# A change to a kernel

A Trainium2 kernel in Tile for eight cores. Each change is traced through the code before it is run; then its result is given, and at the end why.

## The inputs

From the reference program:

~~~python
kernel_name = 'mk_hybrid_d1_jaxref_r4_7e269e'
~~~

The reference program's inputs, by name, type and shape, before any split over the cores:

~~~text
L0_attn_a_x: bfloat16 [2, 2048, 256]
L0_attn_a_W_attn: bfloat16 [256, 768]
L0_attn_a_W_proj: bfloat16 [256, 256]
L0_attn_b_Wq: bfloat16 [256, 256]
L0_attn_b_bq: bfloat16 [256]
L0_attn_b_Wk: bfloat16 [256, 256]
L0_attn_b_bk: bfloat16 [256]
L0_attn_b_Wv: bfloat16 [256, 256]
L0_attn_b_bv: bfloat16 [256]
L0_attn_b_Wo: bfloat16 [256, 256]
L0_attn_b_bo: bfloat16 [256]
L0_attn_b_gamma: bfloat16 [256]
L0_attn_b_beta: bfloat16 [256]
L0_ffn_w1: bfloat16 [1024, 256]
L0_ffn_b1: bfloat16 [1024]
L0_ffn_w2: bfloat16 [256, 1024]
L0_ffn_b2: bfloat16 [256]
~~~

## The kernel

This version passes the check below.

~~~python
import numpy as np
from concourse import bass, mybir
ALU = mybir.AluOpType
ACTF = mybir.ActivationFunctionType
AX = mybir.AxisListType
BF = mybir.dt.bfloat16
F32 = mybir.dt.float32
I32 = mybir.dt.int32
ALL = [list(range(8))]
EPS = 1e-5
SAFE = 1e30
NEG = -1e30
BACKLOG = 1.2
LAG = 1
def input_shard_spec():
    every = ("core_a", "core_b", "hbm")
    group = ("core_b", "hbm")
    return {
        "L0_attn_b_Wq": (None, group),
        "L0_attn_b_Wk": (None, group),
        "L0_attn_b_Wv": (None, group),
        "L0_attn_b_bq": (group,),
        "L0_attn_b_bk": (group,),
        "L0_attn_b_bv": (group,),
        "L0_ffn_w1": (every, None),
        "L0_ffn_w2": (every, None),
    }
def _decay_table():
    nums = np.linspace(0.0, 1.0, 512 - 16 + 1, dtype=np.float32)
    vals = 1.0 - np.power(nums, np.float32(1.0 / np.e))
    vals = np.concatenate([np.ones(15, np.float32), vals]).astype(np.float32)
    dist = np.arange(640)[None, :] - np.arange(128)[:, None]
    return np.where(dist >= 0, vals[np.clip(dist, 0, 511)], 0.0)
def _bf16(a):
    import ml_dtypes
    return np.ascontiguousarray(a.astype(ml_dtypes.bfloat16))
class Layer:
    pass
def kernel(tc, ins, outs):
    nc = tc.nc
    out = outs[0]
    x = ins["L0_attn_a_x"]
    key = np.arange(128)[:, None]
    qry = np.arange(128)[None, :]
    d_decay = nc.inline_tensor(_bf16(_decay_table()), name="c_decay")
    consts = np.concatenate(
        [
            np.eye(128),
            (qry >= key).astype(np.float32),
            ((qry - key) % 32 == 0) / 1024.0,
            np.where(qry >= key, 0.0, NEG),
            np.where(key >= qry, 0.0, NEG),
        ],
        axis=1,
    )
    d_consts = nc.inline_tensor(_bf16(consts), name="c_masks")
    pads = np.isin(np.arange(128) % 32, (16, 17)).astype(np.float32)[:, None]
    d_padk = nc.inline_tensor(pads, name="c_padk")
    with (
        tc.sbuf_pool(name="const", bufs=1) as cp,
        tc.sbuf_pool(name="big", bufs=1) as bp,
        tc.sbuf_pool(name="work", bufs=3) as wp,
        tc.sbuf_pool(name="probs", bufs=6) as pp,
        tc.psum_pool(name="ps_s", bufs=3) as ps_s,
        tc.psum_pool(name="ps_acc", bufs=1) as ps_acc,
        tc.psum_pool(name="ps_m", bufs=1) as ps_m,
    ):
        free_s = [True]
        mbank = ps_m.tile([128, 2, 256], F32, name="mbank")
        turn = [0]
        def mtile(shape, dt, name):
            if free_s[0]:
                return ps_s.tile(shape, dt, name=name, tag="s")
            turn[0] ^= 1
            a = mbank[0 : shape[0], turn[0], :]
            if dt is BF:
                a = a.bitcast(BF)
            a = a[:, 0 : int(np.prod(shape[1:]))]
            if len(shape) == 2:
                return a
            names = "abc"[: len(shape) - 1]
            return a.rearrange(
                f"p ({' '.join(names)}) -> p {' '.join(names)}",
                **{k: v for k, v in zip(names, shape[1:])},
            )
        pid = nc.sync.partition_id()
        x_own = cp.tile([128, 4, 256], BF, name="x_own")
        xsrc = [
            x[b].rearrange("(j c t) d -> c t j d", j=4, c=8)[bass.ds(pid, 1)].rearrange(
                "o t j d -> (o t) j d"
            )
            for b in range(2)
        ]
        for b in range(2):
            nc.sync.dma_start(
                out=x_own[64 * b : 64 * b + 64, 0, :], in_=xsrc[b][:, 0, :]
            )
        cst = cp.tile([128, 640], BF, name="cst")
        nc.scalar.dma_start(out=cst[:], in_=d_consts[:, :])
        decay2 = cp.tile([128, 512], BF, name="decay2")
        ident, tri, fold = cst[:, 0:128], cst[:, 128:256], cst[:, 256:384]
        tri2 = tri.rearrange("p (o q) -> p o q", o=1).broadcast_to([128, 2, 128])
        neg_kq, neg_qk = cst[:, 384:512], cst[:, 512:640]
        padk = cp.tile([128, 1], F32, name="padk")
        nc.scalar.dma_start(out=padk[:], in_=d_padk[:, :])
        A, B = Layer(), Layer()
        A.name, B.name = "A", "B"
        grp = pid % 4
        A.wc = cp.tile([128, 2, 3, 64], BF, name="wcA")
        wa = ins["L0_attn_a_W_attn"].rearrange("(a p) (s c) -> p a s c", p=128, s=3)
        for a in range(2):
            nc.sync.dma_start(
                out=A.wc[:, a, :, :], in_=wa[:, a, :, bass.ds(grp * 64, 64)]
            )
        for b in range(2):
            nc.sync.dma_start(
                out=x_own[64 * b : 64 * b + 64, 1:4, :], in_=xsrc[b][:, 1:4, :]
            )
        decay = cp.tile([128, 640], BF, name="decay")
        nc.scalar.dma_start(out=decay[:], in_=d_decay[:, :])
        nc.scalar.dma_start(out=decay2[:, 0:384], in_=d_decay[:, 0:384])
        nc.scalar.dma_start(out=decay2[:, 384:512], in_=d_decay[:, 0:128])
        w1s = cp.tile([128, 256], BF, name="w1s")
        nc.sync.dma_start(out=w1s[:], in_=ins["L0_ffn_w1"][:, :])
        w2s = cp.tile([128, 256], BF, name="w2s")
        for q in range(4):
            nc.sync.dma_start(
                out=w2s[32 * q : 32 * q + 32, :],
                in_=ins["L0_ffn_w2"][:, 256 * q : 256 * q + 256],
            )
        mhalf = cp.tile([128, 4], F32, name="mhalf")
        onesden = cp.tile([128, 32], BF, name="onesden")
        ones = cp.tile([128, 128], BF, name="ones")
        chk = cp.tile([128, 8], F32, name="chk")
        brow = cp.tile([128, 1536], BF, name="brow")
        yt = cp.tile([128, 16, 32], BF, name="yt")
        for L in (A, B):
            L.wqk = cp.tile([128, 2, 2, 4, 32], BF, name="wqk" + L.name)
            L.bias = cp.tile([128, 2], F32, name="bias" + L.name)
            L.qT = bp.tile([128, 2048], BF, name="qT" + L.name)
            L.kT = bp.tile([128, 2048], BF, name="kT" + L.name)
            L.v = bp.tile([128, 16, 4, 32], BF, name="v" + L.name)
            L.wo = cp.tile([128, 4, 256], BF, name="wo" + L.name)
        def cleared():
            nc.vector.memset(mhalf[:], -0.5)
            nc.gpsimd.memset(brow[:], 0.0)
            nc.gpsimd.memset(A.wo[:], 0.0)
            nc.gpsimd.memset(B.wo[:], 0.0)
            nc.vector.memset(A.wqk[:], 0.0)
            nc.vector.memset(onesden[:, 0:16], 0.0)
            nc.vector.memset(onesden[:, 16:32], 1.0)
            nc.vector.memset(A.bias[:, 0:1], 0.0)
            nc.vector.memset(A.v[:], 0.0)
            nc.vector.memset(ones[:], 1.0)
            nc.vector.memset(B.wqk[:], 0.0)
            nc.vector.memset(yt[:], 0.0)
        def padded_weights(L):
            for s in range(2):
                nc.vector.tensor_copy(
                    L.wqk[:, :, s, :, 0:16],
                    L.wc[:, :, s, :].rearrange("p a (h i) -> p a h i", h=4),
                )
        def stats_of(xs):
            n = len(xs)
            st = wp.tile([128, 4, 6], F32, name="st", bufs=4)
            mv = wp.tile([128, 4, 2], F32, name="mv", bufs=4)
            for i, v in enumerate(xs):
                nc.vector.bn_stats(st[:, i, :], v)
                nc.vector.bn_aggr(mv[:, i, :], st[:, i, :])
            r = wp.tile([128, 4], F32, name="rstd", bufs=4)
            ve = wp.tile([128, 4], F32, name="vareps", bufs=4)
            nc.vector.tensor_scalar(ve[:, 0:n], mv[:, 0:n, 1], EPS, None, op0=ALU.add)
            nc.gpsimd.tensor_tensor(r[:, 0:n], ve[:, 0:n], mhalf[:, 0:n], op=ALU.pow)
            return mv, r
        def normed(v, mv, r, i, dt=BF):
            z = wp.tile([128, 256], dt, name="z" + ("" if dt is BF else "f"))
            nc.vector.tensor_scalar(
                z[:], v, mv[:, i, 0:1], r[:, i : i + 1], op0=ALU.subtract, op1=ALU.mult
            )
            return z
        def transposed(zs):
            pt = mtile([128, len(zs), 2, 128], BF, "pt")
            for i, z in enumerate(zs):
                for a in range(2):
                    nc.tensor.transpose(pt[:, i, a, :], z[:, a * 128 : a * 128 + 128], ident)
            return pt
        def pause(t):
            if not free_s[0]:
                yield t
        def packed(zs, pt, evac=None):
            zv = zs.rearrange("p (b g) a t -> p b g a t", b=2)
            for b in range(2):
                src = pt[:, :, 64 * b : 64 * b + 64]
                if evac == "act" or b == 1 and evac == "both":
                    nc.scalar.copy(zv[:, b, 0], src)
                else:
                    nc.vector.tensor_copy(zv[:, b, 0], src)
            for b in range(2):
                (nc.gpsimd if evac == "act" else nc.vector).tensor_copy(
                    zv[:, b, 1:4].rearrange("p g a t -> p g (a t)"),
                    zv[:, b, 0:1]
                    .rearrange("p g a t -> p g (a t)")
                    .broadcast_to([128, 3, 128]),
                )
        def send_z(xs, tag):
            n = len(xs)
            mv, r = stats_of(xs)
            zs = bp.tile([128, n, 8, 2, 64], BF, name="zs" + tag, tag=f"zs{n}{tag[0]}")
            zr = bp.tile([128, n, 2, 8, 64], BF, name="zr" + tag, tag=f"zr{n}{tag[0]}")
            yield 0.45 * n + 0.9
            z = [normed(v, mv, r, i) for i, v in enumerate(xs)]
            yield 0.35 * n + 0.2
            for i in range(n):
                yield (
                    lambda: transposed([z[i]]),
                    lambda pt: packed(zs[:, i], pt[:, 0]),
                )
            with tc.collective(replica_groups=ALL, shared_outs=[zr[:]], sems=1) as cc:
                inc = 0
                for i in range(n):
                    inc += cc.remote_dma_broadcast_einops(
                        zr[:, i],
                        zs[:, i],
                        remote_sem=cc.sems[0],
                        rearrange="R p S a t -> S p a R t",
                    )
                cc.wait_inc(cc.sems[0], inc, acquire=[zr[:]])
            return zr
        def qkv(L, zr, i, j, first=False):
            w = 512 if first else 256
            def product(s, o, ps=None):
                if ps is None:
                    ps = mtile([128, w], F32, "psqk")
                for a in range(2):
                    nc.tensor.matmul(
                        ps,
                        lhsT=L.wqk[:, a, s].rearrange("p h i -> p (h i)"),
                        rhs=zr[:, i, a, o // 64 : (o + w) // 64],
                        start=a == 0,
                        stop=a == 1,
                    )
                return ps
            def biased(s, o, ps):
                d = (L.qT, L.kT)[s][:, j * 512 + o : j * 512 + o + w]
                if s == 0 and (first or L is A and j < 3):
                    nc.scalar.activation(
                        d, ps[:], ACTF.Identity, bias=L.bias[:, s : s + 1], scale=1.0
                    )
                else:
                    nc.vector.tensor_scalar(d, ps[:], L.bias[:, s : s + 1], None, op0=ALU.add)
            def values():
                pv = mtile([128, 4, 64], F32, "psv")
                for t in range(4):
                    for a in range(2):
                        nc.tensor.matmul(
                            pv[:, t, :],
                            lhsT=zr[:, i, a, 2 * t : 2 * t + 2, :].rearrange("p r t -> p (r t)"),
                            rhs=L.wc[:, a, 2, :],
                            start=a == 0,
                            stop=a == 1,
                        )
                return pv
            def kept(pv):
                o = L.v[:, 4 * j : 4 * j + 4, :, 0:16]
                src = pv[:].rearrange("p t (h i) -> p t h i", h=4)
                if L is A:
                    nc.vector.tensor_copy(o, src)
                else:
                    nc.vector.tensor_tensor(
                        o,
                        src,
                        bv_bc[:]
                        .rearrange("p (o h i) -> p o h i", o=1, h=4)
                        .broadcast_to([128, 4, 4, 16]),
                        op=ALU.add,
                    )
            for o in range(0, 512, w):
                for s in (1, 0) if first else (0, 1):
                    yield lambda ps=None: product(s, o, ps), lambda ps: biased(s, o, ps)
            yield values, kept
        def finish(acc, y, chk):
            T = wp.tile([128, 16, 32], F32, name="T", bufs=2)
            nc.vector.transpose(T[:].rearrange("p c i -> p (c i)"), acc)
            rec = wp.tile([128, 16], F32, name="rec")
            nc.vector.reciprocal(rec[:], T[:, :, 16])
            nc.vector.tensor_tensor(
                yt[:, :, 0:16],
                T[:, :, 0:16],
                rec[:].rearrange("p (c o) -> p c o", o=1).broadcast_to([128, 16, 16]),
                op=ALU.mult,
            )
            nc.vector.transpose(y[:], yt[:].rearrange("p c i -> p (c i)"))
            both = wp.tile([128, 16], F32, name="both")
            nc.vector.scalar_tensor_tensor(
                both[:], T[:, :, 16], 1.0, rec[:], op0=ALU.mult, op1=ALU.add, accum_out=chk
            )
        class Chunk:
            def __init__(self, L, qc, chk):
                self.L, self.qc, self.chk = L, qc, chk
                self.y = bp.tile([128, 512], BF, name=f"y{L.name}{qc}")
                d = 4 * qc
                tiles = [[k] for k in range(d)] + [[d], [d + 1, d + 3], [d + 2]]
                heavy = [t for t in tiles if t[0] >= d - 4 * (L is A)]
                light = [t for t in tiles if t not in heavy]
                order = sorted(
                    [((i + 0.5) / len(light), t) for i, t in enumerate(light)]
                    + [((i + 1.0) / len(heavy), t) for i, t in enumerate(heavy)]
                )
                self.units = [Unit(self, t) for _, t in order]
                self.units[0].first = self.units[-1].last = True
                assert self.units[0].segs[0].off == 0
        class Seg:
            pass
        class Unit:
            def __init__(self, c, kts):
                self.c, self.segs, self.w = c, [], 0
                self.first = self.last = False
                q0 = 4 * c.qc
                for kt in kts:
                    g = Seg()
                    g.kt, g.pos = kt, self.w
                    g.off = max(0, kt - q0) * 128
                    g.w = 512 - g.off
                    g.diag = kt >= q0
                    g.band, g.o = 0, 0
                    if c.L is A and kt >= q0 - 4:
                        g.o = 0 if g.diag else (q0 - kt) * 128
                        g.band = g.w if g.diag else min(512, 640 - g.o)
                    self.w += g.w
                    self.segs.append(g)
                self.diag = self.segs[0].diag
                self.band = sum(g.band for g in self.segs)
                self.S, self.P, self.PD = [None, None], [None, None], [None, None]
            def scores(self):
                L, c = self.c.L, self.c
                for p in range(2):
                    self.S[p] = ps_s.tile([128, 2, 512], F32, name="S", tag="s")
                for g in self.segs:
                    for h in range(4):
                        nc.tensor.matmul(
                            self.S[h // 2][:, h % 2, g.pos : g.pos + g.w],
                            lhsT=L.kT[32 * h : 32 * h + 32, g.kt * 128 : g.kt * 128 + 128],
                            rhs=L.qT[32 * h : 32 * h + 32, c.qc * 512 + g.off : c.qc * 512 + 512],
                            start=True,
                            stop=not (g.diag and L is A),
                        )
                    if g.diag and L is A:
                        for h in range(4):
                            nc.tensor.matmul(
                                self.S[h // 2][:, h % 2, g.pos : g.pos + 128],
                                lhsT=ident,
                                rhs=neg_kq,
                                start=False,
                                stop=True,
                            )
            def exp(self, p):
                w, n = self.w, self.band
                now[0] += 0.07 + w * 2 * 0.82e-3
                P = self.P[p] = pp.tile([128, 2, 512], BF, name="P")
                nc.scalar.activation(P[:, :, 0:w], self.S[p][:, :, 0:w], ACTF.Exp, scale=0.25)
                if self.diag and self.c.L is B:
                    busy(0.07 + 0.14 * len(self.segs))
                    for g in self.segs:
                        m = P[:, :, g.pos : g.pos + 128]
                        nc.vector.tensor_tensor(m, m, tri2, op=ALU.mult)
                if n:
                    busy(0.05 + n * 2 * 0.55e-3)
                    PD = self.PD[p] = pp.tile([128, 2, 512], BF, name="PD")
                    t = decay2 if len(self.segs) == 2 else decay[:, self.segs[0].o :]
                    nc.vector.tensor_tensor(
                        PD[:, :, 0:n],
                        P[:, :, 0:n],
                        t[:, 0:n].rearrange("p (o q) -> p o q", o=1).broadcast_to([128, 2, n]),
                        op=ALU.mult,
                    )
            def weigh(self):
                L, c = self.c.L, self.c
                if self.first:
                    c.acc = ps_acc.tile([128, 512], F32, name="acc", tag="acc")
                for g in self.segs:
                    last = self.last and g is self.segs[-1]
                    for h in range(4):
                        nc.tensor.matmul(
                            c.acc[32 * h : 32 * h + 32, g.off : 512],
                            lhsT=onesden[:] if L is A else L.v[:, g.kt, h, :],
                            rhs=self.P[h // 2][:, h % 2, g.pos : g.pos + g.w],
                            start=self.first,
                            stop=last and not g.band,
                            skip_group_check=True,
                        )
                    if g.band:
                        for h in range(4):
                            nc.tensor.matmul(
                                c.acc[32 * h : 32 * h + 32, g.off : g.off + g.band],
                                lhsT=L.v[:, g.kt, h, :],
                                rhs=self.PD[h // 2][:, h % 2, g.pos : g.pos + g.band],
                                start=False,
                                stop=last,
                                skip_group_check=True,
                            )
                if self.last:
                    busy(2.1)
                    finish(c.acc[:], c.y, c.chk)
        def shift_by_max(L, qc):
            for t in range(4):
                q0 = qc * 512 + t * 128
                M = wp.tile([128, 4, 32], BF, name="M", bufs=1)
                nc.vector.memset(M[:], 0.0)
                for h in range(4):
                    nb = q0 // 512 + 1
                    mx = wp.tile([128, 4], F32, name="mx", bufs=1)
                    for kb in range(nb):
                        w = min(512, q0 + 128 - kb * 512)
                        S = mtile([128, 512], F32, "Sm")
                        nc.tensor.matmul(
                            S[:, 0:w],
                            lhsT=L.qT[32 * h : 32 * h + 32, q0 : q0 + 128],
                            rhs=L.kT[32 * h : 32 * h + 32, kb * 512 : kb * 512 + w],
                            start=True,
                            stop=True,
                        )
                        T = wp.tile([128, 512], F32, name="Tm", bufs=1)
                        if kb == nb - 1:
                            if w > 128:
                                nc.vector.tensor_copy(T[:, 0 : w - 128], S[:, 0 : w - 128])
                            nc.vector.tensor_tensor(
                                T[:, w - 128 : w], S[:, w - 128 : w], neg_qk, op=ALU.add
                            )
                        else:
                            nc.vector.tensor_copy(T[:, 0:w], S[:, 0:w])
                        nc.vector.tensor_reduce(
                            mx[:, kb : kb + 1], T[:, 0:w], axis=AX.X, op=ALU.max
                        )
                    m = wp.tile([128, 1], F32, name="m1", bufs=1)
                    nc.vector.tensor_reduce(
                        m[:], mx[:, 0:nb], axis=AX.X, op=ALU.max, negate=True
                    )
                    nc.vector.tensor_copy(M[:, h, 16:17], m[:])
                    nc.vector.tensor_tensor(
                        M[:, h, 17:18], m[:], M[:, h, 16:17], op=ALU.subtract
                    )
                ps = mtile([128, 128], F32, "psM")
                nc.tensor.matmul(
                    ps[:],
                    lhsT=M[:].rearrange("p h i -> p (h i)"),
                    rhs=ident,
                    start=True,
                    stop=True,
                )
                nc.vector.tensor_tensor(
                    L.qT[:, q0 : q0 + 128], L.qT[:, q0 : q0 + 128], ps[:], op=ALU.add
                )
        def redo(c):
            L = c.L
            shift_by_max(L, c.qc)
            acc = wp.tile([128, 512], F32, name="acc_redo", bufs=1)
            nc.vector.memset(acc[:], 0.0)
            for u in [g for u in c.units for g in u.segs]:
                w, kt = u.w, u.kt
                P = wp.tile([128, 4, 512], BF, name="P_redo", bufs=1)
                for h in range(4):
                    S = mtile([128, 512], F32, "S_redo")
                    nc.tensor.matmul(
                        S[:, 0:w],
                        lhsT=L.kT[32 * h : 32 * h + 32, kt * 128 : kt * 128 + 128],
                        rhs=L.qT[32 * h : 32 * h + 32, c.qc * 512 + u.off : c.qc * 512 + 512],
                        start=True,
                        stop=not u.diag,
                    )
                    if u.diag:
                        nc.tensor.matmul(
                            S[:, 0:128], lhsT=ident, rhs=neg_kq, start=False, stop=True
                        )
                    nc.scalar.activation(P[:, h, 0:w], S[:, 0:w], ACTF.Exp, scale=0.25)
                pv = mtile([128, 512], F32, "pv_redo")
                for h in range(4):
                    nc.tensor.matmul(
                        pv[32 * h : 32 * h + 32, 0:w],
                        lhsT=onesden[:] if L is A else L.v[:, kt, h, :],
                        rhs=P[:, h, 0:w],
                        start=True,
                        stop=not u.band,
                        skip_group_check=True,
                    )
                if u.band:
                    n = u.band
                    PD = wp.tile([128, 4, 512], BF, name="PD_redo", bufs=1)
                    nc.vector.tensor_tensor(
                        PD[:, :, 0:n],
                        P[:, :, 0:n],
                        decay[:, u.o : u.o + n]
                        .rearrange("p (o q) -> p o q", o=1)
                        .broadcast_to([128, 4, n]),
                        op=ALU.mult,
                    )
                    for h in range(4):
                        nc.tensor.matmul(
                            pv[32 * h : 32 * h + 32, 0:n],
                            lhsT=L.v[:, kt, h, :],
                            rhs=PD[:, h, 0:n],
                            start=False,
                            stop=True,
                            skip_group_check=True,
                        )
                nc.vector.tensor_tensor(
                    acc[:, u.off : 512], acc[:, u.off : 512], pv[:, 0:w], op=ALU.add
                )
            c2 = wp.tile([128, 1], F32, name="c2", bufs=1)
            finish(acc[:], c.y, c2[:])
        def send_y(chunks, tag):
            n = len(chunks)
            yr = bp.tile([128, 8, n, 64], BF, name="yr" + tag, tag=f"yr{n}")
            with tc.collective(replica_groups=ALL, shared_outs=[yr[:]], sems=1) as cc:
                inc = 0
                for i, c in enumerate(chunks):
                    inc += cc.remote_dma_broadcast_einops(
                        yr[:, :, i],
                        c.y[:].rearrange("p (s t) -> p s t", s=8),
                        remote_sem=cc.sems[0],
                        rearrange="R p S t -> S p R t",
                    )
                cc.wait_inc(cc.sems[0], inc, acquire=[yr[:]])
            return yr
        def project(L, yr, i):
            ps = mtile([128, 256], F32, "pspr")
            for b in range(2):
                o = ps[64 * b : 64 * b + 64, :]
                if L is B:
                    nc.tensor.matmul(
                        o,
                        lhsT=ones[:, 0:64],
                        rhs=brow[:, 1280:1536],
                        start=True,
                        stop=False,
                        skip_group_check=True,
                    )
                for g in range(4):
                    nc.tensor.matmul(
                        o,
                        lhsT=yr[:, 4 * b + g, i, :],
                        rhs=L.wo[:, g, :],
                        start=g == 0 and L is A,
                        stop=g == 3,
                        skip_group_check=True,
                    )
            return ps
        def hidden(z_t, R0, n, bias):
            ph = mtile([128, n, 128], F32, "ph")
            for q in range(n):
                R = R0 + q
                if bias:
                    nc.tensor.matmul(
                        ph[:, q, :],
                        lhsT=brow[:, R * 128 : R * 128 + 128],
                        rhs=ones[:],
                        start=True,
                        stop=False,
                    )
                for a in range(2):
                    nc.tensor.matmul(
                        ph[:, q, :],
                        lhsT=wT[:, R, a * 128 : a * 128 + 128],
                        rhs=z_t[:, a, :],
                        start=a == 0 and not bias,
                        stop=a == 1,
                    )
            return ph
        def front(L, chunks, hp, tag, last=False):
            n = len(chunks)
            yield from pause(1.8)
            yr = send_y(chunks, L.name + tag)
            yield from pause(2.2 + 0.4 * n)
            for i, c in enumerate(chunks):
                c.xa = bp.tile([128, 256], F32, name=f"xa_{c.qc}", tag=f"xa_{c.qc}")
                if L is A:
                    yield (
                        lambda: project(L, yr, i),
                        lambda ps: nc.vector.tensor_tensor(
                            c.xa[:], x_own[:, c.qc, :], ps[:], op=ALU.add
                        ),
                    )
                    continue
                if last:
                    t = project(L, yr, i)
                else:
                    t = wp.tile([128, 256], F32, name="yo")
                    yield (
                        lambda: project(L, yr, i),
                        lambda ps: nc.vector.tensor_copy(t[:], ps[:]),
                    )
                mv, r = stats_of([t[:]])
                yield 1.4
                u = wp.tile([128, 256], F32, name="yn")
                nc.vector.scalar_tensor_tensor(
                    u[:], t[:], mv[:, 0, 0:1], gam[:], op0=ALU.subtract, op1=ALU.mult
                )
                nc.vector.scalar_tensor_tensor(
                    c.xa[:], u[:], r[:, 0:1], c.of_a.x2b[:], op0=ALU.mult, op1=ALU.add
                )
            mv, r = stats_of([c.xa[:] for c in chunks])
            yield 0.45 * n + 0.9
            z = [normed(c.xa[:], mv, r, i) for i, c in enumerate(chunks)]
            yield 0.35 * n + 0.2
            zt = wp.tile([128, 2, 2, 128], BF, name="zt", bufs=2)
            yield (
                lambda: transposed(z),
                lambda pt: nc.vector.tensor_copy(zt[:, 0:n], pt[:]),
            )
            yield 0.5
            while not have_w:
                yield 0.5
            if last:
                for R in (0, 4):
                    ph = hidden(zt[:, 0], R, 4, True)
                    nc.scalar.activation(hp[:, 0, R : R + 4, :], ph[:], ACTF.Gelu)
                return
            for i in range(n):
                for R in range(0, 8, 2):
                    yield (
                        lambda: hidden(zt[:, i], R, 2, False),
                        lambda ph: nc.vector.tensor_tensor(
                            hp[:, i, R : R + 2, :],
                            ph[:],
                            b1T[:, R : R + 2]
                            .rearrange("p (r o) -> p r o", o=1)
                            .broadcast_to([128, 2, 128]),
                            op=ALU.add,
                        ),
                    )
        def gelu(hp, n, tag):
            yield from pause(0.5)
            hT = bp.tile([128, n, 8, 128], BF, name="hT" + tag, tag=f"hT{n}")
            nc.scalar.activation(
                hT[:].rearrange("p n r t -> p (n r t)"),
                hp.rearrange("p n r t -> p (n r t)"),
                ACTF.Gelu,
            )
            now[0] += 2.56 + 0.85 * n
            return hT
        def back(chunks, outs_, hT):
            def product(i):
                po = mtile([128, 256], F32, "po")
                nc.tensor.matmul(
                    po[:], lhsT=ones[:], rhs=brow[:, 1024:1280], start=True, stop=False
                )
                for R in range(8):
                    nc.tensor.matmul(
                        po[:],
                        lhsT=hT[:, i, R, :],
                        rhs=wT[:, :, 256 + 32 * R : 256 + 32 * R + 32],
                        start=False,
                        stop=R == 7,
                    )
                return po
            for i, c in enumerate(chunks):
                yield (
                    lambda: product(i),
                    lambda po: nc.vector.tensor_tensor(outs_[i], c.xa[:], po[:], op=ALU.add),
                )
        def hidden_rows(n, tag):
            return bp.tile([128, n, 8, 128], BF, name="hp" + tag, tag=f"hp{n}")
        def end_a(chunks, hp, tag, last=False):
            for c in chunks:
                c.x2 = bp.tile([128, 256], F32, name=f"x2_{c.qc}", tag=f"x2_{c.qc}")
                c.x2b = bp.tile([128, 256], F32, name=f"x2b_{c.qc}", tag=f"x2b_{c.qc}")
            hT = hp if last else (yield from gelu(hp, len(chunks), "A" + tag))
            yield from back(chunks, [c.x2[:] for c in chunks], hT)
            zr = yield from send_z([c.x2[:] for c in chunks], "B" + tag)
            for c in chunks:
                nc.gpsimd.tensor_tensor(c.x2b[:], c.x2[:], bet[:], op=ALU.add)
            yield from pause(1.7 + 0.75 * len(chunks))
            while not have_b:
                yield 0.5
            for i, c in enumerate(chunks):
                yield from qkv(B, zr, i, c.qc)
                ready.add(c.qc)
        def end_b(chunks, hp, tag, flags=False, last=False):
            n = len(chunks)
            w = 258 if flags else 256
            x4 = bp.tile([128, n, w], BF, name="x4" + tag, tag=f"x4{n}")
            og = bp.tile([128, 8, n, w], BF, name="og" + tag, tag=f"og{n}")
            if flags:
                ok = wp.tile([128, 8], BF, name="ok", bufs=1)
                nc.vector.tensor_scalar(ok[:], chk[:], SAFE, None, op0=ALU.is_lt)
                with nc.allow_low_precision("counts up to eight"):
                    nc.vector.tensor_reduce(
                        x4[:, 0, 256:257], ok[:], axis=AX.X, op=ALU.add
                    )
                nc.vector.memset(x4[:, 0, 257:258], 0.0)
            hT = hp if last else (yield from gelu(hp, n, "B" + tag))
            yield from back(chunks, [x4[:, i, 0:256] for i in range(n)], hT)
            yield from pause(0.5)
            with tc.collective(replica_groups=ALL, shared_outs=[og[:]], sems=1) as cc:
                inc = 0
                for i in range(n):
                    inc += cc.remote_dma_broadcast_einops(
                        og[:, :, i], x4[:, i, :], remote_sem=cc.sems[0], repeat="R p f -> S p R f"
                    )
                cc.wait_inc(cc.sems[0], inc, acquire=[og[:]])
            for i, c in enumerate(chunks):
                j = c.qc
                for b in range(2):
                    eng = nc.scalar if free_s[0] and b == 1 else nc.sync
                    eng.dma_start(
                        out=out[b, j * 512 : j * 512 + 512, :].rearrange(
                            "(r t) d -> t r d", r=8
                        ),
                        in_=og[64 * b : 64 * b + 64, :, i, 0:256],
                    )
            return og
        def signs(w, tag):
            lt = wp.tile([128, 256], BF, name="lt" + tag, bufs=1)
            nc.vector.tensor_scalar(lt[:], w[:], 0.0, None, op0=ALU.is_lt)
            sg = wp.tile([128, 256], BF, name="sg" + tag, bufs=1)
            nc.vector.scalar_tensor_tensor(
                sg[:], w[:], 0.0, lt[:], op0=ALU.is_gt, op1=ALU.subtract
            )
            return sg
        def abs_sum(w, tag):
            al = wp.tile([128, 1], F32, name="al" + tag, bufs=1)
            nc.vector.tensor_reduce(
                al[:], w[:], axis=AX.X, op=ALU.add, apply_absolute_value=True
            )
            return al
        def run(gen):
            while True:
                try:
                    got = next(gen)
                    if isinstance(got, tuple):
                        got[1](got[0]())
                except StopIteration as e:
                    return e.value
        ENG = {
            mybir.EngineType.PE,
            mybir.EngineType.Activation,
            mybir.EngineType.DVE,
        }
        zrA = [
            bp.tile([128, 1, 2, 8, 64], BF, name=f"zrA{j}", tag=f"zrA{j}") for j in range(4)
        ]
        def early(j, mv, r, i, evac):
            z = normed(x_own[:, j, :], mv, r, i)
            pt = transposed([z])
            zs = bp.tile([128, 1, 8, 2, 64], BF, name=f"zsA{j}", tag=f"zsA{j}")
            packed(zs[:, 0], pt[:, 0], evac)
            return zs
        def sent(cc, sem, j, zs):
            return cc.remote_dma_broadcast_einops(
                zrA[j][:, 0], zs[:, 0], remote_sem=sem, rearrange="R p S a t -> S p a R t"
            )
        with tc.manual_schedule(engines=ENG | {mybir.EngineType.Pool}):
            cleared()
            with tc.collective(
                replica_groups=ALL, shared_outs=[zrA[0][:], zrA[1][:]], sems=2
            ) as cc:
                mv0, r0 = stats_of([x_own[:, 0, :]])
                nc.vector.tensor_copy(A.bias[:, 1:2], padk[:])
                padded_weights(A)
                zs0 = early(0, mv0, r0, 0, "both")
                inc0 = sent(cc, cc.sems[0], 0, zs0)
                mv1, r1 = stats_of([x_own[:, 1, :]])
                cc.wait_inc(cc.sems[0], inc0, acquire=[zrA[0][:]])
                zs1 = early(1, mv1, r1, 0, "both")
                inc1 = sent(cc, cc.sems[1], 1, zs1)
                first = qkv(A, zrA[0], 0, 0, first=True)
                for _ in range(2):
                    fill, empty = next(first)
                    empty(fill())
                mv2, r2 = stats_of([x_own[:, j, :] for j in (2, 3)])
                nc.gpsimd.memset(B.v[:], 1.0)
                cc.wait_inc(cc.sems[1], inc1, acquire=[zrA[1][:]])
        for n, o, c in (
            ("L0_ffn_b1", 0, 1024),
            ("L0_ffn_b2", 1024, 256),
            ("L0_attn_b_bo", 1280, 256),
        ):
            nc.sync.dma_start(
                out=brow[0:1, o : o + c], in_=ins[n].rearrange("(o c) -> o c", o=1)
            )
        for L, n in ((A, "L0_attn_a_W_proj"), (B, "L0_attn_b_Wo")):
            w = ins[n].rearrange("(g h i) d -> h i g d", g=4, h=4)
            for h in range(4):
                nc.sync.dma_start(out=L.wo[32 * h : 32 * h + 16, :, :], in_=w[h])
        B.wc = cp.tile([128, 2, 3, 64], BF, name="wcB")
        for s, n in enumerate(("q", "k", "v")):
            nc.sync.dma_start(
                out=B.wc[:, :, s, :],
                in_=ins["L0_attn_b_W" + n].rearrange("(a p) c -> p a c", p=128),
            )
        b_small = cp.tile([128, 2], BF, name="b_small")
        for s, n in enumerate(("q", "k")):
            bv = ins["L0_attn_b_b" + n].rearrange("(h i o) -> h i o", h=4, o=1)
            for h in range(4):
                nc.sync.dma_start(
                    out=b_small[32 * h : 32 * h + 16, s : s + 1], in_=bv[h]
                )
        bv_bc = cp.tile([128, 64], BF, name="bv_bc")
        gam = cp.tile([128, 256], BF, name="gam")
        bet = cp.tile([128, 256], BF, name="bet")
        for t, n, c in ((bv_bc, "bv", 64), (gam, "gamma", 256), (bet, "beta", 256)):
            nc.sync.dma_start(
                out=t[:],
                in_=ins["L0_attn_b_" + n].rearrange("(o c) -> o c", o=1).broadcast_to([128, c]),
            )
        wT = cp.tile([128, 8, 512], BF, name="wT")
        b1T = cp.tile([128, 8], F32, name="b1T")
        def ffn_weights():
            wsend = cp.tile([128, 512], BF, name="wsend")
            al2 = abs_sum(w2s, "2")
            parts = wp.tile([128, 4], BF, name="parts", bufs=1)
            rest = wp.tile([128, 2], F32, name="rest", bufs=1)
            nc.vector.tensor_copy(parts[:, 0:1], al2[:])
            nc.vector.tensor_tensor(rest[:, 0:1], al2[:], parts[:, 0:1], op=ALU.subtract)
            nc.vector.tensor_copy(parts[:, 1:2], rest[:, 0:1])
            nc.vector.tensor_tensor(
                rest[:, 1:2], rest[:, 0:1], parts[:, 1:2], op=ALU.subtract
            )
            nc.vector.tensor_copy(parts[:, 2:3], rest[:, 1:2])
            yield 1.0
            alpha2 = wp.tile([128, 1], F32, name="alpha2", bufs=1)
            def folded():
                ps = mtile([128, 4], F32, "ps_al")
                for k in range(3):
                    nc.tensor.matmul(
                        ps[:, 0:1],
                        lhsT=fold,
                        rhs=parts[:, k : k + 1],
                        start=k == 0,
                        stop=k == 2,
                    )
                return ps
            yield folded, lambda ps: nc.vector.tensor_copy(alpha2[:], ps[:, 0:1])
            al1 = abs_sum(w1s, "1")
            nc.vector.tensor_scalar(al1[:], al1[:], 1.0 / 256, None, op0=ALU.mult)
            s1 = signs(w1s, "1")
            nc.vector.tensor_scalar(s1[:], s1[:], al1[:, 0:1], None, op0=ALU.mult)
            yield 1.0
            yield (
                lambda: transposed([s1]),
                lambda p1: nc.vector.tensor_copy(
                    wsend[:, 0:256].rearrange("p (a c) -> p a c", a=2), p1[:, 0]
                ),
            )
            s2 = signs(w2s, "2")
            nc.vector.tensor_scalar(s2[:], s2[:], alpha2[:, 0:1], None, op0=ALU.mult)
            yield 1.0
            yield (
                lambda: transposed([s2]),
                lambda p2: nc.vector.tensor_copy(
                    wsend[:, 256:512].rearrange("p (q a d) -> p a q d", q=4, a=2),
                    p2[:, 0].rearrange("p a (q d) -> p a q d", q=4),
                ),
            )
            def biases():
                ps = mtile([128, 8], F32, "psb1")
                for R in range(8):
                    nc.tensor.matmul(
                        ps[:, R : R + 1],
                        lhsT=brow[:, R * 128 : R * 128 + 128],
                        rhs=ones[:, 0:1],
                        start=True,
                        stop=True,
                    )
                return ps
            yield biases, lambda ps: nc.vector.tensor_copy(b1T[:], ps[:])
            with tc.collective(replica_groups=ALL, shared_outs=[wT[:]], sems=1) as cc:
                inc = cc.remote_dma_broadcast_einops(
                    wT[:], wsend[:], remote_sem=cc.sems[0], repeat="R p f -> S p R f"
                )
                cc.wait_inc(cc.sems[0], inc, acquire=[wT[:]])
            yield from pause(3.0)
            have_w.append(True)
        def prepare_b():
            padded_weights(B)
            yield 0.75
            bz = cp.tile([128, 2], F32, name="bz")
            nc.vector.memset(bz[:], 0.0)
            for h in range(4):
                nc.vector.tensor_copy(
                    bz[32 * h : 32 * h + 16, :], b_small[32 * h : 32 * h + 16, :]
                )
            nc.vector.tensor_copy(B.bias[:, 0:1], bz[:, 0:1])
            nc.vector.tensor_add(B.bias[:, 1:2], bz[:, 1:2], padk[:])
            have_b.append(True)
        ready_a, ready, have_w, have_b = {0, 1}, set(), [], []
        now = [0.0]
        vector = [0.0]
        def busy(t):
            vector[0] = max(vector[0], now[0]) + t
        def start_a():
            while hooks:
                yield 0.1
            yield from second
            yield from qkv(A, zrA[2], 0, 2)
            ready_a.add(2)
            yield from ffn_weights()
            yield from qkv(A, zrA[3], 0, 3)
            ready_a.add(3)
            yield from prepare_b()
        ca = [Chunk(A, j, chk[:, j : j + 1]) for j in range(4)]
        cb = [Chunk(B, j, chk[:, 4 + j : 5 + j]) for j in range(4)]
        for i, c in enumerate(cb):
            c.of_a = ca[i]
        hps = {}
        def after(c):
            L, i = c.L, c.qc
            if L is A:
                if i == 0:
                    return
                cs = ca[0:2] if i == 1 else [c]
                tag = "PPQY"[i]
                hp = hidden_rows(len(cs), "A" + tag)
                yield from front(A, cs, hp[:], tag)
                yield from end_a(cs, hp[:], tag)
            elif i == 1:
                hps[B] = hidden_rows(3, "BX")
                yield from front(B, cb[0:2], hps[B][:, 0:2], "P")
                have_p.add(B)
            elif i == 2:
                yield from front(B, cb[2:3], hps[B][:, 2:3], "Q")
                while B not in have_p:
                    yield 0.5
                yield from end_b(cb[0:3], hps[B][:], "X")
            elif i == 3:
                hp = hidden_rows(1, "BY")
                yield from front(B, cb[3:4], hp[:], "Y", last=True)
                og_last.append((yield from end_b(cb[3:4], hp[:], "Y", flags=True, last=True)))
        have_p = set()
        og_last = []
        stream = [u for c in ca + cb for u in c.units]
        side, due = [[], [start_a()]], [0.0, 0.0]
        held, full = [None, None], []
        def start(k, gen):
            if not side[k]:
                due[k] = now[0]
            side[k].append(gen)
        def step(lanes=(0, 1)):
            if vector[0] > now[0] + BACKLOG:
                return
            if full:
                k, empty, ps = full.pop()
                empty(ps)
                busy(0.45)
            for k in lanes:
                while side[k] and due[k] <= now[0] and not (full and full[0][0] == k):
                    if held[k] is None:
                        try:
                            got = next(side[k][0])
                        except StopIteration:
                            side[k].pop(0)
                            continue
                        if not isinstance(got, tuple):
                            due[k] = now[0] + got
                            continue
                        held[k] = got
                    if full:
                        break
                    fill, empty = held[k]
                    held[k] = None
                    full.append((k, empty, fill()))
        def force(lanes):
            now[0] = max(now[0], vector[0] - BACKLOG)
            if not full:
                now[0] = max(now[0], min(due[k] for k in lanes if side[k]))
            step(lanes)
        def need(u):
            have = ready_a if u.c.L is A else ready
            while u.c.qc not in have:
                force([1] if u.c.L is A or u.c.qc == 2 else [0])
        with tc.manual_schedule(engines=ENG):
            n = len(stream)
            stream[0].scores()
            free_s[0] = False
            run(first)
            z23 = [normed(x_own[:, j, :], mv2, r2, j - 2) for j in (2, 3)]
            second = qkv(A, zrA[1], 0, 1, first=True)
            both = ps_s.tile([128, 2, 512], F32, name="psqk1", tag="s")
            def chunk_one():
                fill, empty = next(second)
                empty(fill(both[:, turn2.pop(), :]))
            turn2 = [1, 0]
            def chunks_two_three():
                zss = []
                for j in (2, 3):
                    pt = transposed([z23[j - 2]])
                    zss.append(
                        bp.tile([128, 1, 8, 2, 64], BF, name=f"zsA{j}", tag=f"zsA{j}")
                    )
                    packed(zss[-1][:, 0], pt[:, 0], "act")
                with tc.collective(
                    replica_groups=ALL,
                    shared_outs=[zrA[2][:], zrA[3][:]],
                    sems=1,
                    stream="chunks 2 and 3",
                ) as cc:
                    inc = sum(sent(cc, cc.sems[0], j, zss[j - 2]) for j in (2, 3))
                    cc.wait_inc(cc.sems[0], inc, acquire=[zrA[2][:], zrA[3][:]])
            hooks = {(0, 0): chunk_one, (0, 1): chunk_one, (1, 1): chunks_two_three}
            done = 0
            def weigh(k):
                u = stream[k]
                u.weigh()
                if u.last and k < n - 1:
                    start(1 if u.c in (ca[2], cb[1]) else 0, after(u.c))
            for k, u in enumerate(stream):
                u.exp(0)
                hooks.pop((k, 0), lambda: None)()
                if k + 1 < n:
                    need(stream[k + 1])
                    stream[k + 1].scores()
                step()
                u.exp(1)
                hooks.pop((k, 1), lambda: None)()
                while done <= k - LAG - stream[done].first:
                    weigh(done)
                    done += 1
                step()
            while done < n:
                weigh(done)
                done += 1
            while full or any(side):
                force((0, 1))
            free_s[0] = True
            run(after(cb[3]))
        ps = mtile([1, 8], F32, "pschk")
        nc.tensor.matmul(
            ps[:], lhsT=ones[:, 0:1], rhs=og_last[0][:, :, 0, 256], start=True, stop=True
        )
        cnt = wp.tile([1, 1], I32, name="cnt", bufs=1)
        nc.vector.tensor_reduce(cnt[:], ps[:], axis=AX.X, op=ALU.min)
        v = nc.values_load(
            cnt[0:1, 0:1],
            engines=(
                mybir.EngineType.PE,
                mybir.EngineType.Activation,
                mybir.EngineType.DVE,
                mybir.EngineType.Pool,
                mybir.EngineType.SP,
            ),
            min_val=0,
            max_val=1024,
        )
        with tc.If(v < 1024):
            for L, cs in ((A, ca), (B, cb)):
                for c in cs:
                    redo(c)
                    hp = hidden_rows(1, L.name + "R")
                    run(front(L, [c], hp[:], "R", last=True))
                    if L is A:
                        run(end_a([c], hp[:], "R", last=True))
                    else:
                        run(end_b([c], hp[:], "R", last=True))
~~~

## The check

Each version is built for the chip and then run in the instruction-level simulator with its race detector on. The run must end, and the outputs must be finite and agree with the reference within bounds. A version can fail by a data race, a semaphore race, a deadlock, NaN or inf, wrong values, a read of memory that it has not written, or a refusal by the build. The simulator fills memory that was never written with NaN and refuses most reads of bytes that still belong to an earlier tile. Tile gives a tile its slot at its first write; tiles of one tag take their slots in the order in which the code first writes them, while other ready work may be reordered; a deadlock over slots is found when the kernel is built.

## Change 1, to the kernel above

~~~diff
--- before.py
+++ after.py
@@ -891,6 +891,7 @@
             while hooks:
                 yield 0.1
             yield from second
+            yield 3.0
             yield from qkv(A, zrA[2], 0, 2)
             ready_a.add(2)
             yield from ffn_weights()
@@ -976,17 +977,23 @@
             second = qkv(A, zrA[1], 0, 1, first=True)
             both = ps_s.tile([128, 2, 512], F32, name="psqk1", tag="s")
             def chunk_one():
-                fill, empty = next(second)
-                empty(fill(both[:, turn2.pop(), :]))
-            turn2 = [1, 0]
+                for p in (1, 0):
+                    products.append((next(second), both[:, p, :]))
+                    products[-1][0][0](both[:, p, :])
+                (_, keep), ps = products.pop(0)
+                keep(ps)
+            def chunk_one_queries():
+                (_, keep), ps = products.pop()
+                keep(ps)
+            products, pts, zss = [], [], []
+            def turned():
+                pts.extend(transposed([z]) for z in z23)
             def chunks_two_three():
-                zss = []
                 for j in (2, 3):
-                    pt = transposed([z23[j - 2]])
                     zss.append(
                         bp.tile([128, 1, 8, 2, 64], BF, name=f"zsA{j}", tag=f"zsA{j}")
                     )
-                    packed(zss[-1][:, 0], pt[:, 0], "act")
+                    packed(zss[-1][:, 0], pts[j - 2][:, 0], "act")
                 with tc.collective(
                     replica_groups=ALL,
                     shared_outs=[zrA[2][:], zrA[3][:]],
@@ -995,7 +1002,12 @@
                 ) as cc:
                     inc = sum(sent(cc, cc.sems[0], j, zss[j - 2]) for j in (2, 3))
                     cc.wait_inc(cc.sems[0], inc, acquire=[zrA[2][:], zrA[3][:]])
-            hooks = {(0, 0): chunk_one, (0, 1): chunk_one, (1, 1): chunks_two_three}
+            hooks = {
+                (0, 0): chunk_one,
+                (0, 1): chunk_one_queries,
+                (1, 0): turned,
+                (1, 1): chunks_two_three,
+            }
             done = 0
             def weigh(k):
                 u = stream[k]
~~~

### Trace

1. The hunks, in order.
 - `start_a` gains `yield 3.0` between `yield from second` and `qkv(A, zrA[2], 0, 2)`. It touches only the modelled clock `due[1]`.
 - `chunk_one` now advances `second` twice, fills both halves of the PSUM tile `both` (tag "s"), and drains one. `chunk_one_queries` drains the other. `turned` transposes `z23` into two `mtile` slices. `chunks_two_three` reads `pts` rather than making `pt` itself.
 - `hooks` now has four entries: (0,0), (0,1), (1,0), (1,1).

2. The added `yield 3.0`. `step` handles a non-tuple with `due[k] = now[0] + got`, so lane 1 rests for 3.0 modelled units. `need` for chunk 2 calls `force([1])`, which raises `now[0]` to `due` when `full` is empty. The loop therefore still advances. No instruction is added, and this place closes.

3. `turned` and the bank `mbank`. At (1,0) `free_s[0]` is False, so each `mtile([128, 1, 2, 128], BF)` flips `turn[0]` and takes one half of `[128, 2, 256]` F32. A half is 1024 bytes and a transpose output needs 256 × 2 = 512 bytes. Two transposes use the two halves, so neither overwrites the other.
 Could something else take a half between (1,0) and (1,1)? The `step()` in between runs lane 1, where `start_a` is still in `while hooks`, because (1,1) is not yet popped. Lane 0 is empty, since no chunk has been weighed to its end. So both halves survive until `packed` reads them.
 A PE transpose of 2-byte elements clears the bits of its bank, as the Trainium skill's PSUM page says, but nothing accumulates there at this time. Its data stays intact, with unit step and an even length. `packed` with "act" uses `nc.scalar.copy` from PSUM and `nc.gpsimd.tensor_copy` between SBUF tiles, which is legal. Tile orders the reads of this bank after the transposes. The place closes.

4. Slots of tag "s". There are three slots, `bufs=3`. `stream[0].scores()` takes two and `both` takes the third. At (0,0) two products fill `both`. Then `stream[1].scores()` needs two slots. The first is released by `exp(0)` of unit 0. The second is released by `exp(1)` of unit 0, or by `both` when its readers finish.
 In first-write order, `S[0]` of unit 1 follows `both`; its slot is the one freed by `exp(0)`. `S[1]` of unit 1 waits on `exp(1)` of unit 0, which does not depend on unit 1's scores. PE waits there and Activation moves on. `chunk_one_queries` is issued after `exp(1)` and depends only on products that PE has already issued. No cycle is seen.

5. `hooks` and `second`. `second = qkv(A, zrA[1], 0, 1, first=True)`, with w = 512, so `for o in range(0, 512, 512)` gives o = 0 once, and `for s in (1, 0)` gives keys first, then queries. Each trip executes
 `yield lambda ps=None: product(s, o, ps), lambda ps: biased(s, o, ps)`.
 The question is whether both pairs may be held at once. Neither lambda binds `s` as a default argument. Both close over the variable `s` of the one generator frame.

6. `chunk_one` by hand.
 - p = 1: `next(second)` stops with s = 1. `products[-1][0][0](both[:, 1, :])` runs `product(1, 0, ps)` at once, so half 1 holds the keys' product, made with `A.wqk[:, a, 1]`.
 - p = 0: `next(second)` resumes the frame and stops with s = 0. The fill runs `product(0, 0, ps)`, so half 0 holds the queries' product.
 - `(_, keep), ps = products.pop(0)` takes the first pair, whose ps is half 1. `keep(ps)` evaluates `biased(s, o, ps)` with the frame's present s, which is now 0.
 Inside, `d = (L.qT, L.kT)[s][:, j * 512 + o : j * 512 + o + w]` is `A.qT[:, 512:1024]`. The branch `s == 0 and (first ...)` holds, so ScalarE writes the keys' product into `A.qT` with the bias column 0.

7. `chunk_one_queries` at (0,1): `products.pop()` gives the second pair, half 0. Again s = 0, so `A.qT[:, 512:1024]` is written a second time, now with the right queries. Tile orders the two writes, so qT ends correct. But no `biased` call runs with s = 1 for j = 1.
 The old `chunk_one` called `empty(fill(...))` before the next `next(second)`, so s was still 1 at the keys' drain. `step` likewise drains a lane's pair before it advances the generator.

8. Does another line write `A.kT[:, 512:1024]`? `L.kT` is declared as `bp.tile([128, 2048], BF, name="kT" + L.name)`. `cleared` memsets wqk, bias, v, wo, ones, yt and others, but not kT. `first` covers j = 0, the later calls in `start_a` cover j = 2 and 3, and `yield from second` in `start_a` has only `values, kept` left, which writes `L.v`. `shift_by_max` updates qT alone. So columns 512 to 1023 of A's kT have no writer.

9. Who reads them? `scores` uses `lhsT=L.kT[32 * h : 32 * h + 32, g.kt * 128 : g.kt * 128 + 128]`. For chunk A qc = 0 the key tiles are 0 to 3, columns 0 to 511, all written. For qc = 1, d = 4 and tiles are [0], [1], [2], [3], [4], [5, 7], [6]. Tile 4 reads columns 512 to 639, none of them written. `need` does not guard this, as `ready_a` starts as {0, 1}. Chunks 2 and 3 read these tiles as well. The bytes are the NaN fill of never-written memory.

10. Weighing. The slot order, the mbank halves and the clock change close. The keys of chunk 1 are certain to be drained into the wrong tensor on every schedule, because the closure is resolved in Python while the kernel is built. The first consequence met is the score matmul of key tile 4 taking its stationary operand from never-written SBUF. So the forecast is a failure by reading unwritten memory, with NaN the nearest alternative label.

Verdict before the run: it reads memory that it has not written, or goes out of bounds (chance of passing: 3 in 100).

### Result

The version read memory that it had not written, or went out of bounds.

~~~text
concourse.bass_interp.WorkerFailure: Worker process crashed during simulation: 2 (exit code 1), 3 (exit code 1), 5 (exit code 1), 6 (exit code 1), 7 (exit code 1)
Worker 2 raised RuntimeError: Attempt to read data for sbuf tensor kTA_151 (id: 23) accessed memory that's uninitialized
(The other workers' errors are in this exception's `raised`, and on stderr.)
~~~

## Trying a fix

Steps 6 to 8 found it: the late-bound `s` sends both drains to `A.qT`, leaving `A.kT[:, 512:1024]` unwritten; the message's kTA_151 (id: 23) is that tile, reported by worker 2. Binding `s` and `o` at the yield repairs every held pair; no other drain outlives its advance.

~~~diff
--- before.py
+++ after.py
@@ -277,5 +277,8 @@
             for o in range(0, 512, w):
                 for s in (1, 0) if first else (0, 1):
-                    yield lambda ps=None: product(s, o, ps), lambda ps: biased(s, o, ps)
+                    yield (
+                        lambda ps=None, s=s, o=o: product(s, o, ps),
+                        lambda ps, s=s, o=o: biased(s, o, ps),
+                    )
             yield values, kept
         def finish(acc, y, chk):
~~~

The first popped pair now keeps s = 1 and writes keys through VectorE into `A.kT`; the second keeps s = 0 and writes queries. All callers pass at most `ps`, so the defaults stand. The fault hid the rest of the run: two `mbank` halves held across a step, and the order after `yield 3.0`. Recounting that order and the two `mbank` halves held across a step shows no cycle or overlap, so passing is likely. Chance of passing: 90 in 100.

The patched version passed the check.

The pass confirms that per-pair values of `s` and `o` are enough, and that no second fault in the change stops the check; the patched version was not run on a chip. The patch cures the fault, adds no wait beyond those that Tile makes for the keys' write to `A.kT`, and gives up no part of the change. No run tested `yield 3.0`, `turned` or the early fill alone. The lambdas in `front` and `back` still look up `i` late, and stay right while each pair is drained before the next advance.

## Why change 1 failed

The rule is Python's late binding of closures, seen in the code: a lambda looks up the generator's `s` when it is called, not when it is yielded. In the kernel before the change the same lambdas were safe because each pair was drained before the next `next`. The first read refused is likely that of key tile 4. A chip would be harmed too (not run): by the code, the scores would use whatever bytes lay there.

The trace in hindsight. The forecast was right, and the patched version bears it out. Step 6 decided it, by evaluating `biased` with the frame's present s, and step 8 confirmed that kT columns 512 to 1023 have no other writer. The simulator stopped at the read itself, so NaN, the nearest alternative label, was not what it reported. The recounts of the 1024-byte half, the 512-byte transpose and key tile 4 at columns 512 to 639 agree with the code.

To carry over. When a change advances a generator again before calling the lambdas it yielded earlier, check whether those lambdas read variables of the generator's frame that the advance rebinds, such as loop variables, and with which value each buffer is then written.
